# A change to a kernel

A Trainium2 kernel in Tile for eight cores. Each change is traced through the code before it is run; then its result is given, and at the end why.

## The inputs

From the reference program:

~~~python
kernel_name = 'mk_decoder_preln_d1_seqx_r4_526f86'
~~~

The reference program's inputs, by name, type and shape, before any split over the cores:

~~~text
x: bfloat16 [4, 512, 512]
ctx_2048: bfloat16 [4, 512, 512]
L0_attn_Wq: bfloat16 [512, 512]
L0_attn_Wk: bfloat16 [128, 512]
L0_attn_Wv: bfloat16 [128, 512]
L0_attn_Wo: bfloat16 [512, 512]
L0_ffn_w_gate: bfloat16 [2048, 512]
L0_ffn_w_up: bfloat16 [2048, 512]
L0_ffn_w_down: bfloat16 [512, 2048]
~~~

## The kernel

This version passes the check below.

~~~python
import numpy as np
from concourse import bass, mybir
from concourse.masks import make_identity
BF = mybir.dt.bfloat16
F32 = mybir.dt.float32
I8 = mybir.dt.int8
ACT = mybir.ActivationFunctionType
ALU = mybir.AluOpType
AX = mybir.AxisListType
GROUPS = [list(range(8))]
NEG = -1e30
MAGIC = 12582912.0
EPS = 1e-5
def input_shard_spec():
    c8 = ("core_a", "core_b", "hbm")
    return {
        "x": (("core_a", "core_b"), None, None),
        "ctx_2048": (("core_a", "core_b"), None, None),
        "L0_ffn_w_gate": (c8, None),
        "L0_ffn_w_up": (c8, None),
        "L0_ffn_w_down": (None, c8),
    }
def kernel(tc, ins, outs):
    nc = tc.nc
    out = outs[0]
    V, S, G, T_ = nc.vector, nc.scalar, nc.gpsimd, nc.tensor
    from contextlib import ExitStack
    with ExitStack() as es:
        cp = es.enter_context(tc.sbuf_pool(name="const", bufs=1))
        wk = es.enter_context(tc.sbuf_pool(name="work", bufs=2))
        w1 = es.enter_context(tc.sbuf_pool(name="work1", bufs=1))
        pp = es.enter_context(tc.sbuf_pool(name="probs", bufs=3))
        ps_x = es.enter_context(tc.psum_pool(name="ps_x", bufs=2))
        ps_s = es.enter_context(tc.psum_pool(name="ps_s", bufs=2))
        ps_o = es.enter_context(tc.psum_pool(name="ps_o", bufs=1))
        ps_m = es.enter_context(tc.psum_pool(name="ps_m", bufs=1))
        xn = cp.tile([128, 4, 512], BF, name="xn")
        for t in range(4):
            (nc.sync if t % 2 == 0 else nc.scalar).dma_start(
                out=xn[:, t], in_=ins["x"][0, t * 128:(t + 1) * 128, :])
        wnat = {}
        for n, q in (("L0_attn_Wq", nc.sync), ("L0_attn_Wk", nc.scalar), ("L0_attn_Wv", nc.scalar)):
            o = ins[n].shape[0]
            wnat[n] = cp.tile([128, o // 128, 512], BF, name=n)
            q.dma_start(out=wnat[n][:], in_=ins[n][:, :].rearrange("(t p) i -> p t i", p=128))
        fw = cp.tile([128, 3, 1024], BF, name="fw")
        nc.scalar.dma_start(out=fw[:, 0].rearrange("p (t i) -> p t i", t=2),
                            in_=ins["L0_ffn_w_gate"][:, :].rearrange("(t p) i -> p t i", p=128))
        nc.sync.dma_start(out=fw[:, 1].rearrange("p (t i) -> p t i", t=2),
                          in_=ins["L0_ffn_w_up"][:, :].rearrange("(t p) i -> p t i", p=128))
        nc.scalar.dma_start(out=fw[:, 2].rearrange("p (t i) -> p t i", t=4),
                            in_=ins["L0_ffn_w_down"][:, :].rearrange("(t p) i -> p t i", p=128))
        wo = cp.tile([128, 4, 512], BF, name="wo")
        nc.sync.dma_start(out=wo[:], in_=ins["L0_attn_Wo"][:, :].rearrange("(t p) i -> p t i", p=128))
        pid = nc.partition_id()
        par = pid % 2
        xo = cp.tile([128, 2, 512], BF, name="xo")
        co = cp.tile([128, 2, 512], BF, name="co")
        for dst, src in ((xo, ins["x"]), (co, ins["ctx_2048"])):
            v = src[0, :, :].rearrange("(t s w p) f -> s w p t f", t=2, s=2, w=2)
            for s in range(2):
                nc.sync.dma_start(out=dst[64 * s:64 * s + 64, :, :], in_=v[s, bass.ds(par, 1)])
        ident = cp.tile([128, 128], BF, name="ident")
        make_identity(nc, ident[:])
        ones = cp.tile([128, 128], F32, name="ones")
        G.memset(ones[:], 1.0)
        nhalf = cp.tile([128, 4], F32, name="nhalf")
        G.memset(nhalf[:], -0.5)
        ones_b = cp.tile([128, 128], BF, name="ones_b")
        G.memset(ones_b[:], 1.0)
        sel = cp.tile([128, 2, 4, 64], BF, name="sel")
        G.memset(sel[:], 0.0)
        big = cp.tile([128, 2, 192], BF, name="big")
        G.memset(big[:], 0.0)
        for i in range(4):
            v = sel[32 * i:32 * i + 32]
            G.affine_select(out=v, in_=v, compare_op=ALU.not_equal, fill=1.0, base=0,
                            pattern=[[-32, 2], [0, 4], [1, 64]], channel_multiplier=-1)
            v = big[32 * i:32 * i + 32]
            G.affine_select(out=v, in_=v, compare_op=ALU.is_ge, fill=NEG, base=64,
                            pattern=[[32, 2], [-1, 192]], channel_multiplier=1)
        mk = cp.tile([128, 2, 128], BF, name="mk")
        G.tensor_copy(mk[:], big[:, :, bass.ds(64 - par * 64, 128)])
        e16 = cp.tile([1, 4, 32], BF, name="e16")
        G.memset(e16[:], 0.0)
        G.memset(e16[:, :, 16:17], 1.0)
        onerow = cp.tile([1, 512], BF, name="onerow")
        G.memset(onerow[:], 1.0)
        mxh = [cp.tile([128, 2, 2, 2, 4, 32], BF, name="mxh%d" % T) for T in range(2)]
        for T in range(2):
            G.memset(mxh[T][:], 0.0)
        wqT = cp.tile([128, 4, 4, 8, 32], BF, name="wqT")
        V.memset(wqT[:], 0.0)
        wkT = cp.tile([128, 4, 8, 32], BF, name="wkT")
        V.memset(wkT[:], 0.0)
        vp = cp.tile([128, 4, 8, 17], BF, name="vp")
        G.memset(vp[:], 1.0)
        vT = cp.tile([128, 2, 4, 2, 65], BF, name="vT")
        G.memset(vT[:], 1.0)
        def layernorm_stats(src, n, tag):
            st = wk.tile([128, n, 6], F32, name="st" + tag)
            mv = wk.tile([128, n, 2], F32, name="mv" + tag)
            rs = wk.tile([128, n], F32, name="rs" + tag)
            for t in range(n):
                V.bn_stats(st[:, t], src(t))
                V.bn_aggr(mv[:, t], st[:, t])
            G.tensor_scalar(rs[:], mv[:, :, 1], EPS, None, ALU.add)
            G.tensor_tensor(rs[:], rs[:], nhalf[:, 0:n], ALU.pow)
            return mv, rs
        xl = cp.tile([128, 4, 512], BF, name="xl")
        xlT = cp.tile([128, 4, 512], BF, name="xlT")
        for t in range(4):
            mv, rs = layernorm_stats(lambda _: xn[:, t], 1, "a")
            V.tensor_scalar(xl[:, t], xn[:, t], mv[:, 0, 0:1], rs[:, 0:1], ALU.subtract, ALU.mult)
            pt = ps_x.tile([128, 4, 128], BF, name="x")
            for k in range(4):
                T_.transpose(pt[:, k], xl[:, t, k * 128:(k + 1) * 128], ident[:])
            V.tensor_copy(xlT[:, :, t * 128:(t + 1) * 128], pt[:])
        for k in range(4):
            pt = ps_x.tile([128, 4, 128], BF, name="x")
            for ob in range(4):
                T_.transpose(pt[:, ob], wnat["L0_attn_Wq"][:, ob, k * 128:(k + 1) * 128], ident[:])
            S.copy(wqT[:, k, :, :, 0:16].rearrange("p j g d -> p g j d"),
                          pt[:].rearrange("p b (g j d) -> p (b g) j d", g=2, j=4))
        pt = ps_x.tile([128, 4, 128], BF, name="x")
        for k in range(4):
            T_.transpose(pt[:, k], wnat["L0_attn_Wk"][:, 0, k * 128:(k + 1) * 128], ident[:])
        S.copy(wkT[:, :, :, 0:16], pt[:].rearrange("p k (g d) -> p k g d", d=16))
        wvT = cp.tile([128, 4, 128], BF, name="wvT")
        pt = ps_x.tile([128, 4, 128], BF, name="x")
        for k in range(4):
            T_.transpose(pt[:, k], wnat["L0_attn_Wv"][:, 0, k * 128:(k + 1) * 128], ident[:])
        S.copy(wvT[:], pt[:])
        qT = [cp.tile([128, 4, 4, 64], BF, name="qT%d" % s) for s in range(2)]
        kT = [cp.tile([128, 512], BF, name="kT%d" % s) for s in range(2)]
        own = xlT[:].rearrange("p k (t w q) -> p k t w q", t=4, w=2)
        for s in range(2):
            pm = ps_m.tile([128, 512], F32, name="mm")
            for k in range(4):
                T_.matmul(pm[:], wkT[:, k, 4 * s:4 * s + 4, :], xlT[:, k, :], start=(k == 0), stop=False)
            T_.matmul(pm[:], e16[:].rearrange("p c d -> p (c d)"), onerow[:], start=False, stop=True)
            S.copy(kT[s][:], pm[:])
            for jp in range(2):
                pm = ps_x.tile([128, 2, 4, 64], F32, name="x")
                for jj in range(2):
                    for k in range(4):
                        T_.matmul(pm[:, jj], wqT[:, k, 2 * jp + jj, 4 * s:4 * s + 4, :], own[:, k, :, bass.ds(par, 1), :],
                                  start=(k == 0), stop=(k == 3))
                (V.tensor_copy if jp else S.copy)(qT[s][:, :, 2 * jp:2 * jp + 2, :].rearrange("p t j q -> p j t q"), pm[:])
        pm = ps_m.tile([128, 4, 128], F32, name="mm")
        for t in range(4):
            for k in range(4):
                T_.matmul(pm[:, t], xlT[:, k, t * 128:(t + 1) * 128], wvT[:, k], start=(k == 0), stop=(k == 3))
        S.copy(vp[:, :, :, 0:16], pm[:].rearrange("p t (g d) -> p t g d", d=16))
        woT = cp.tile([128, 4, 512], BF, name="woT")
        for k in range(4):
            pt = ps_x.tile([128, 4, 128], BF, name="x")
            for ob in range(4):
                T_.transpose(pt[:, ob], wo[:, ob, k * 128:(k + 1) * 128], ident[:])
            S.copy(woT[:, k].rearrange("p (b o) -> p b o", b=4), pt[:])
        for T in range(2):
            pt = ps_x.tile([128, 4, 128], BF, name="x")
            for nb in range(4):
                T_.transpose(pt[:, nb], co[:, T, nb * 128:(nb + 1) * 128], ident[:])
            S.copy(vT[:, T, :, :, 0:64], pt[:].rearrange("p n (h c) -> p n h c", h=2))
        def max_pass(T, s):
            for t2 in range(2):
                t = 2 * T + t2
                W = (t + 1) * 128
                npk = 2 if t < 2 else 1
                for jp0 in range(0, 2, npk):
                    for c in range(4):
                        r = slice(32 * c, 32 * c + 32)
                        st = ps_x.tile([128, npk, W], F32, name="x")
                        for i in range(npk):
                            T_.matmul(st[:, i], qT[s][r, t, 2 * (jp0 + i):2 * (jp0 + i) + 2, :], kT[s][r, 0:W],
                                      start=True, stop=False)
                            for rb in range(2):
                                T_.matmul(st[:, i, W - 128:W], sel[r, rb, 0:2, :], mk[r, rb, :],
                                          start=False, stop=(rb == 1))
                        V.tensor_reduce(mxh[T][:, s, t2, jp0:jp0 + npk, c, 16], st[:], axis=AX.X, op=ALU.max, negate=True)
            q2 = wk.tile([128, 2, 4, 64], BF, name="q2_%d" % s)
            pt = ps_m.tile([128, 4, 128], BF, name="mm")
            for t2 in range(2):
                for jp in range(2):
                    T_.transpose(pt[:, t2 * 2 + jp], mxh[T][:, s, t2, jp].rearrange("p c d -> p (c d)"), ident[:])
            V.tensor_tensor(q2[:].rearrange("p t j q -> p (t j q)"), pt[:].rearrange("p a b -> p (a b)"),
                            qT[s][:, 2 * T:2 * T + 2].rearrange("p t j q -> p (t j q)"), ALU.add)
            return q2
        def exp_pass(T, s, q2, on):
            ot = ps_o.tile([128, 4, 4, 17], F32, name="o")
            first = True
            for c in range(4):
                g = 4 * s + c
                r = slice(32 * c, 32 * c + 32)
                prs = []
                for k0 in range(0, 2 * T + 2, 2):
                    st = ps_s.tile([128, 1024], F32, name="s")
                    pr = pp.tile([128, 1024], BF, name="p")
                    diag = k0 == 2 * T
                    q = q2[r].rearrange("p t j q -> p j t q")
                    T_.matmul(st[:, 0:512], kT[s][r, k0 * 128:(k0 + 1) * 128], q, start=True, stop=not diag)
                    if diag:
                        for rb in range(2):
                            T_.matmul(st[:, 0:512].rearrange("p (j t q) -> p j t q", j=4, t=2)[:, :, 0, :],
                                      mk[r, rb, :], sel[r, rb], start=False, stop=(rb == 1))
                        T_.matmul(st[:, 512:768], kT[s][r, (k0 + 1) * 128:(k0 + 2) * 128], q2[r, 1], start=True, stop=False)
                        for rb in range(2):
                            T_.matmul(st[:, 512:768], mk[r, rb, :], sel[r, rb], start=False, stop=(rb == 1))
                    else:
                        T_.matmul(st[:, 512:1024], kT[s][r, (k0 + 1) * 128:(k0 + 2) * 128], q, start=True, stop=True)
                    n = 768 if diag else 1024
                    S.activation(pr[:, 0:n], st[:, 0:n], ACT.Exp, scale=0.25)
                    prs.append(pr)
                for j in range(4):
                    for kt in range(2 * T + 1):
                        p0 = (kt % 2) * 512 + j * 128
                        T_.matmul(ot[:, c, j, :], prs[kt // 2][:, p0:p0 + 128], vp[:, kt, g, :],
                                  start=first, stop=False, skip_group_check=True)
                        first = False
                for j in range(4):
                    p0 = 512 + j * 64
                    T_.matmul(ot[64:128, c, j, :], prs[-1][:, p0:p0 + 64], vp[:, 2 * T + 1, g, :],
                              start=False, stop=True, skip_group_check=True)
            ov = ot[:].rearrange("p c j d -> p (c j) d")
            rr = wk.tile([128, 16], F32, name="rr")
            V.reciprocal(rr[:], ov[:, :, 16])
            V.tensor_tensor(on[:, s * 256:(s + 1) * 256].rearrange("p (a d) -> p a d", d=16), ov[:, :, 0:16],
                            rr[:].unsqueeze(2).to_broadcast([128, 16, 16]), ALU.mult)
        def attn_out(T, on):
            pt = ps_m.tile([128, 4, 128], BF, name="mm")
            for k in range(4):
                T_.transpose(pt[:, k], on[:, k * 128:(k + 1) * 128], ident[:])
            oT = wk.tile([128, 4, 128], BF, name="oT")
            S.copy(oT[:], pt[:])
            pm = ps_m.tile([128, 512], F32, name="mm")
            for k in range(4):
                T_.matmul(pm[:], oT[:, k], woT[:, k], start=(k == 0), stop=(k == 3))
            x2 = wk.tile([128, 512], F32, name="x2")
            V.tensor_tensor(x2[:], pm[:], xo[:, T], ALU.add)
            mv, rs = layernorm_stats(lambda _: x2[:], 1, "b")
            qx = wk.tile([128, 512], BF, name="qx")
            V.tensor_scalar(qx[:], x2[:], mv[:, 0, 0:1], rs[:, 0:1], ALU.subtract, ALU.mult)
            return x2, qx
        x3 = cp.tile([128, 2, 512], F32, name="x3")
        def xattn(T, x2, qx):
            rn = wk.tile([128, 4, 2, 64], BF, name="rn")
            dgs = []
            for hh in range(2):
                r = slice(64 * hh, 64 * hh + 64)
                nm = wk.tile([128, 4], F32, name="nm")
                dg = wk.tile([128, 4, 128], BF, name="dg")
                for mb in range(4):
                    st = ps_x.tile([128, 512], F32, name="x")
                    T_.matmul(st[:], qx[r, mb * 128:(mb + 1) * 128], co[r, T, :], start=True, stop=True)
                    V.tensor_reduce(nm[:, mb:mb + 1], st[:], axis=AX.X, op=ALU.max, negate=True)
                    G.tensor_scalar(dg[:, mb], ident[:], nm[:, mb:mb + 1], None, ALU.mult)
                dgs.append(dg)
            for hh in range(2):
                r = slice(64 * hh, 64 * hh + 64)
                dg = dgs[hh]
                prs = []
                for half in range(2):
                    st = ps_s.tile([128, 1024], F32, name="s")
                    pr = pp.tile([128, 1024], BF, name="p")
                    for n2 in range(2):
                        nb = 2 * half + n2
                        T_.matmul(st[:, n2 * 512:(n2 + 1) * 512], co[r, T, nb * 128:(nb + 1) * 128], qx[r, :],
                                  start=True, stop=False)
                    for n2 in range(2):
                        T_.matmul(st[:, n2 * 512:(n2 + 1) * 512], ones_b[:], dg[:], start=False, stop=True)
                    S.activation(pr[:], st[:], ACT.Exp, scale=0.125)
                    prs.append(pr)
                ot = ps_o.tile([128, 4, 65], F32, name="o")
                for mb in range(4):
                    for nb in range(4):
                        p0 = (nb % 2) * 512 + mb * 128
                        T_.matmul(ot[:, mb], prs[nb // 2][:, p0:p0 + 128], vT[:, T, nb, hh],
                                  start=(nb == 0), stop=(nb == 3))
                rx = wk.tile([128, 4], F32, name="rx")
                V.reciprocal(rx[:], ot[:, :, 64])
                V.tensor_tensor(rn[:, :, hh], ot[:, :, 0:64], rx[:].unsqueeze(2).to_broadcast([128, 4, 64]), ALU.mult)
            pt = ps_m.tile([128, 4, 128], BF, name="mm")
            for mb in range(4):
                T_.transpose(pt[:, mb], rn[:, mb].rearrange("p h c -> p (h c)"), ident[:])
            V.tensor_tensor(x3[:, T], x2[:], pt[:].rearrange("p a b -> p (a b)"), ALU.add)
        on0 = wk.tile([128, 512], BF, name="on")
        q2a = [max_pass(0, s) for s in range(2)]
        for s in range(2):
            exp_pass(0, s, q2a[s], on0)
        x20, qx0 = attn_out(0, on0)
        q2b0 = max_pass(1, 0)
        fwT = cp.tile([128, 3, 1024], BF, name="fwT")
        asum = cp.tile([128, 4], F32, name="asum")
        G.memset(asum[:], 0.0)
        junk = w1.tile([128, 1024], BF, name="junk")
        for m in range(3):
            S.activation(junk[:], fw[:, m], ACT.Abs, accum_out=asum[:, m:m + 1])
        pm = ps_m.tile([128, 4], F32, name="mm")
        T_.matmul(pm[:], ones[:], asum[:], start=True, stop=True)
        tot = cp.tile([128, 4], F32, name="tot")
        V.tensor_copy(tot[:], pm[:])
        tot_all = cp.tile([128, 8, 4], F32, name="tot_all")
        with tc.collective(replica_groups=GROUPS, shared_outs=[tot_all[:]], sems=1, stream="tot") as cc:
            (recv,) = cc.sems
            inc = cc.remote_dma_broadcast_einops(tot_all[:], tot[:], remote_sem=recv, repeat="R p f -> S p R f")
            cc.wait_inc(recv, inc, acquire=[tot_all[:]])
        wsc = cp.tile([128, 4], F32, name="wsc")
        V.tensor_reduce(wsc[:], tot_all[:].rearrange("p r f -> p f r"), axis=AX.X, op=ALU.add)
        V.tensor_scalar(wsc[:], wsc[:], 1.0 / 1048576.0, EPS, ALU.mult, ALU.add)
        thr = cp.tile([128, 2, 4], F32, name="thr")
        V.tensor_scalar(thr[:, 0], wsc[:], 0.5, None, ALU.mult)
        V.tensor_scalar(thr[:, 1], wsc[:], -0.5, None, ALU.mult)
        wq_all = cp.tile([128, 3, 8, 1024], BF, name="wq_all")
        wq_mine = cp.tile([128, 3, 1024], BF, name="wq_mine")
        for m in range(3):
            if m < 2:
                pt = ps_m.tile([128, 4, 2, 128], BF, name="mm")
                for k in range(4):
                    for ob in range(2):
                        T_.transpose(pt[:, k, ob], fw[:, m, ob * 512 + k * 128:ob * 512 + (k + 1) * 128], ident[:])
            else:
                pt = ps_m.tile([128, 2, 4, 128], BF, name="mm")
                for ii in range(2):
                    for ob in range(4):
                        T_.transpose(pt[:, ii, ob], fw[:, m, ob * 256 + ii * 128:ob * 256 + (ii + 1) * 128], ident[:])
            S.copy(fwT[:, m], pt[:].rearrange("p a b c -> p (a b c)"))
        for m in range(3):
            neg = w1.tile([128, 1024], BF, name="neg")
            V.tensor_scalar(neg[:], fwT[:, m], thr[:, 1, m:m + 1], None, ALU.is_lt)
            V.scalar_tensor_tensor(wq_mine[:, m], fwT[:, m], thr[:, 0, m:m + 1], neg[:], ALU.is_gt, ALU.subtract)
            with tc.collective(replica_groups=GROUPS, shared_outs=[wq_all[:, m]], sems=1, stream="w%d" % m) as cc:
                (recv,) = cc.sems
                inc = cc.remote_dma_broadcast_einops(wq_all[:, m], wq_mine[:, m], remote_sem=recv,
                                                     repeat="R p f -> S p R f")
                cc.wait_inc(recv, inc, acquire=[wq_all[:, m]])
        xattn(0, x20, qx0)
        q2b1 = max_pass(1, 1)
        on1 = wk.tile([128, 512], BF, name="on")
        exp_pass(1, 0, q2b0, on1)
        exp_pass(1, 1, q2b1, on1)
        x21, qx1 = attn_out(1, on1)
        xattn(1, x21, qx1)
        for T in range(2):
            mv, rs = layernorm_stats(lambda _: x3[:, T], 1, "c")
            xl3 = wk.tile([128, 512], F32, name="xl3")
            V.tensor_scalar(xl3[:], x3[:, T], mv[:, 0, 0:1], rs[:, 0:1], ALU.subtract, ALU.mult)
            sc = wk.tile([128, 8], F32, name="sc")
            V.tensor_reduce(sc[:, 0:1], xl3[:], axis=AX.X, op=ALU.max, apply_absolute_value=True)
            V.tensor_scalar(sc[:, 1:2], sc[:, 0:1], 1.0 / 127.0, EPS, ALU.mult, ALU.add)
            V.reciprocal(sc[:, 2:3], sc[:, 1:2])
            xq8 = wk.tile([128, 512], I8, name="xq8")
            xq = wk.tile([128, 512], BF, name="xq")
            V.tensor_scalar(xq8[:], xl3[:], sc[:, 2:3], None, ALU.mult)
            V.tensor_copy(xq[:], xq8[:])
            V.tensor_scalar(sc[:, 3:4], sc[:, 1:2], wsc[:, 0:1], 0.5, ALU.mult, ALU.mult)
            V.scalar_tensor_tensor(sc[:, 4:5], sc[:, 1:2], wsc[:, 1:2], sc[:, 3:4], ALU.mult, ALU.mult)
            pt = ps_m.tile([128, 4, 128], BF, name="mm")
            for k in range(4):
                T_.transpose(pt[:, k], xq[:, k * 128:(k + 1) * 128], ident[:])
            xqT = wk.tile([128, 4, 128], BF, name="xqT")
            S.copy(xqT[:], pt[:])
            h = wk.tile([128, 4, 512], BF, name="h")
            am = wk.tile([128, 4], F32, name="am")
            for oc in range(4):
                gu = []
                for m in range(2):
                    if T == 0:
                        st = ps_x.tile([128, 512], F32, name="x")
                    elif m == 0:
                        st2 = ps_s.tile([128, 2, 512], F32, name="s")
                        st = st2[:, 0]
                    else:
                        st = st2[:, 1]
                    w = wq_all[:, m].rearrange("p r (k o) -> p k r o", k=4)
                    for k in range(4):
                        T_.matmul(st[:], xqT[:, k], w[:, k, 2 * oc:2 * oc + 2, :], start=(k == 0), stop=(k == 3))
                    gu.append(st)
                th = wk.tile([128, 512], F32, name="th")
                S.activation(th[:], gu[0][:], ACT.Tanh, scale=sc[:, 3:4])
                a = wk.tile([128, 512], F32, name="a")
                V.scalar_tensor_tensor(a[:], th[:], 1.0, gu[0][:], ALU.add, ALU.mult)
                V.scalar_tensor_tensor(h[:, oc], a[:], sc[:, 4:5], gu[1][:], ALU.mult, ALU.mult)
                V.tensor_reduce(am[:, oc:oc + 1], h[:, oc], axis=AX.X, op=ALU.max, apply_absolute_value=True)
            V.tensor_reduce(sc[:, 5:6], am[:], axis=AX.X, op=ALU.max)
            V.tensor_scalar(sc[:, 6:7], sc[:, 5:6], 1.0 / 127.0, EPS, ALU.mult, ALU.add)
            V.reciprocal(sc[:, 7:8], sc[:, 6:7])
            dsc = wk.tile([128, 1], F32, name="dsc")
            V.tensor_scalar(dsc[:], sc[:, 6:7], wsc[:, 2:3], None, ALU.mult)
            hqT = wk.tile([128, 16, 128], BF, name="hqT")
            pm = ps_o.tile([128, 512], F32, name="o")
            for oc in range(4):
                h8 = wk.tile([128, 512], I8, name="h8")
                hq = wk.tile([128, 512], BF, name="hq")
                V.tensor_scalar(h8[:], h[:, oc], sc[:, 7:8], None, ALU.mult)
                (G if oc % 2 else V).tensor_copy(hq[:], h8[:])
                pt = ps_m.tile([128, 4, 128], BF, name="mm")
                for k in range(4):
                    T_.transpose(pt[:, k], hq[:, k * 128:(k + 1) * 128], ident[:])
                S.copy(hqT[:, oc * 4:oc * 4 + 4], pt[:])
                for i in range(oc * 4, oc * 4 + 4):
                    T_.matmul(pm[:], hqT[:, i], wq_all[:, 2, i // 2, (i % 2) * 512:(i % 2) * 512 + 512],
                              start=(i == 0), stop=(i == 15))
            y = wk.tile([128, 512], BF, name="y")
            V.scalar_tensor_tensor(y[:], pm[:], dsc[:], x3[:, T], ALU.mult, ALU.add)
            ya = w1.tile([128, 8, 512], BF, name="ya")
            with tc.collective(replica_groups=GROUPS, shared_outs=[ya[:]], sems=1, stream="y%d" % T) as cc:
                (recv,) = cc.sems
                inc = cc.remote_dma_broadcast_einops(ya[:], y[:], remote_sem=recv, repeat="R p f -> S p R f")
                cc.wait_inc(recv, inc, acquire=[ya[:]])
            ov = out[:, :, :].rearrange("b (t s w p) f -> t s p b w f", t=2, s=2, w=2)
            yv = ya[:].rearrange("p (b w) f -> p b w f", w=2)
            for s in range(2):
                for w in range(2):
                    (nc.sync if s == 0 else nc.scalar).dma_start(out=ov[T, s][:, :, w, :],
                                                                 in_=yv[64 * s:64 * s + 64, :, w, :])
~~~

## The check

Each version is built for the chip and then run in the instruction-level simulator with its race detector on. The run must end, and the outputs must be finite and agree with the reference within bounds. A version can fail by a data race, a semaphore race, a deadlock, NaN or inf, wrong values, a read of memory that it has not written, or a refusal by the build. The simulator fills memory that was never written with NaN and refuses most reads of bytes that still belong to an earlier tile. Tile gives a tile its slot at its first write; tiles of one tag take their slots in the order in which the code first writes them, while other ready work may be reordered; a deadlock over slots is found when the kernel is built. The race detector takes semaphore waits and drains, with what follows from them, as order. Queue order serves between TensorE's matmuls and transposes, except in the row-tile case below; on another engine it does not order a compute instruction's write after an earlier compute instruction's read, whatever the distance. It also counts as data races, when nothing orders them, two engines on one PSUM bank and 32-partition quadrant, reads included; two matmuls from different row tiles of one tiling mode into one bank and quadrant; and two Pool instructions in which different Q7 cores both read or both write the same 16 partitions, the cores being counted from each operand's start partition. A wait on an engine's compute instruction covers its earlier compute instructions. Most reads of SBUF or PSUM bytes last written under another tensor's name are refused, padding included.

## Change 1, to the kernel above

~~~diff
--- before.py
+++ after.py
@@ -29,9 +29,9 @@
         cp = es.enter_context(tc.sbuf_pool(name="const", bufs=1))
         wk = es.enter_context(tc.sbuf_pool(name="work", bufs=2))
         w1 = es.enter_context(tc.sbuf_pool(name="work1", bufs=1))
-        pp = es.enter_context(tc.sbuf_pool(name="probs", bufs=3))
-        ps_x = es.enter_context(tc.psum_pool(name="ps_x", bufs=2))
-        ps_s = es.enter_context(tc.psum_pool(name="ps_s", bufs=2))
+        pp = es.enter_context(tc.sbuf_pool(name="probs", bufs=8))
+        ps_x = es.enter_context(tc.psum_pool(name="ps_x", bufs=3))
+        ps_s = es.enter_context(tc.psum_pool(name="ps_s", bufs=3))
         ps_o = es.enter_context(tc.psum_pool(name="ps_o", bufs=1))
         ps_m = es.enter_context(tc.psum_pool(name="ps_m", bufs=1))
         xn = cp.tile([128, 4, 512], BF, name="xn")
@@ -62,41 +62,26 @@
                 nc.sync.dma_start(out=dst[64 * s:64 * s + 64, :, :], in_=v[s, bass.ds(par, 1)])
         ident = cp.tile([128, 128], BF, name="ident")
         make_identity(nc, ident[:])
-        ones = cp.tile([128, 128], F32, name="ones")
-        G.memset(ones[:], 1.0)
         nhalf = cp.tile([128, 4], F32, name="nhalf")
         G.memset(nhalf[:], -0.5)
+        wqT = cp.tile([128, 4, 4, 8, 32], BF, name="wqT")
+        V.memset(wqT[:].rearrange("p k j g d -> p (k j g d)").bitcast(F32), 0.0)
+        wkT = cp.tile([128, 4, 8, 32], BF, name="wkT")
+        V.memset(wkT[:].rearrange("p k g d -> p (k g d)").bitcast(F32), 0.0)
+        ones = cp.tile([128, 128], F32, name="ones")
+        V.memset(ones[:], 1.0)
         ones_b = cp.tile([128, 128], BF, name="ones_b")
-        G.memset(ones_b[:], 1.0)
-        sel = cp.tile([128, 2, 4, 64], BF, name="sel")
-        G.memset(sel[:], 0.0)
+        V.memset(ones_b[:], 1.0)
+        d32 = cp.tile([128, 32], BF, name="d32")
+        G.tensor_tensor(d32[:], ident[:, 0:32], ident[:, 32:64], ALU.add)
+        G.tensor_tensor(d32[:], d32[:], ident[:, 64:96], ALU.add)
+        G.tensor_tensor(d32[:], d32[:], ident[:, 96:128], ALU.add)
         big = cp.tile([128, 2, 192], BF, name="big")
-        G.memset(big[:], 0.0)
+        G.memset(big[:].rearrange("p a b -> p (a b)").bitcast(F32), 0.0)
         for i in range(4):
-            v = sel[32 * i:32 * i + 32]
-            G.affine_select(out=v, in_=v, compare_op=ALU.not_equal, fill=1.0, base=0,
-                            pattern=[[-32, 2], [0, 4], [1, 64]], channel_multiplier=-1)
             v = big[32 * i:32 * i + 32]
             G.affine_select(out=v, in_=v, compare_op=ALU.is_ge, fill=NEG, base=64,
                             pattern=[[32, 2], [-1, 192]], channel_multiplier=1)
-        mk = cp.tile([128, 2, 128], BF, name="mk")
-        G.tensor_copy(mk[:], big[:, :, bass.ds(64 - par * 64, 128)])
-        e16 = cp.tile([1, 4, 32], BF, name="e16")
-        G.memset(e16[:], 0.0)
-        G.memset(e16[:, :, 16:17], 1.0)
-        onerow = cp.tile([1, 512], BF, name="onerow")
-        G.memset(onerow[:], 1.0)
-        mxh = [cp.tile([128, 2, 2, 2, 4, 32], BF, name="mxh%d" % T) for T in range(2)]
-        for T in range(2):
-            G.memset(mxh[T][:], 0.0)
-        wqT = cp.tile([128, 4, 4, 8, 32], BF, name="wqT")
-        V.memset(wqT[:], 0.0)
-        wkT = cp.tile([128, 4, 8, 32], BF, name="wkT")
-        V.memset(wkT[:], 0.0)
-        vp = cp.tile([128, 4, 8, 17], BF, name="vp")
-        G.memset(vp[:], 1.0)
-        vT = cp.tile([128, 2, 4, 2, 65], BF, name="vT")
-        G.memset(vT[:], 1.0)
         def layernorm_stats(src, n, tag):
             st = wk.tile([128, n, 6], F32, name="st" + tag)
             mv = wk.tile([128, n, 2], F32, name="mv" + tag)
@@ -109,13 +94,25 @@
             return mv, rs
         xl = cp.tile([128, 4, 512], BF, name="xl")
         xlT = cp.tile([128, 4, 512], BF, name="xlT")
-        for t in range(4):
-            mv, rs = layernorm_stats(lambda _: xn[:, t], 1, "a")
-            V.tensor_scalar(xl[:, t], xn[:, t], mv[:, 0, 0:1], rs[:, 0:1], ALU.subtract, ALU.mult)
-            pt = ps_x.tile([128, 4, 128], BF, name="x")
-            for k in range(4):
-                T_.transpose(pt[:, k], xl[:, t, k * 128:(k + 1) * 128], ident[:])
-            V.tensor_copy(xlT[:, :, t * 128:(t + 1) * 128], pt[:])
+        e16 = cp.tile([1, 4, 32], BF, name="e16")
+        onerow = cp.tile([1, 512], BF, name="onerow")
+        mv, rs = layernorm_stats(lambda t: xn[:, t], 4, "a")
+        sel = cp.tile([128, 2, 4, 64], BF, name="sel")
+        G.memset(sel[:].rearrange("p a b c -> p (a b c)").bitcast(F32), 0.0)
+        for rb in range(2):
+            G.tensor_copy(sel[:, rb, :, 32 * rb:32 * rb + 32], d32[:].unsqueeze(1).to_broadcast([128, 4, 32]))
+        mk = cp.tile([128, 2, 128], BF, name="mk")
+        G.tensor_copy(mk[:], big[:, :, bass.ds(64 - par * 64, 128)])
+        G.memset(e16[:], 0.0)
+        G.memset(e16[:, :, 16:17], 1.0)
+        G.memset(onerow[:], 1.0)
+        mxh = [cp.tile([128, 2, 2, 2, 4, 32], BF, name="mxh%d" % T) for T in range(2)]
+        for T in range(2):
+            G.memset(mxh[T][:].rearrange("p a b c d e -> p (a b c d e)").bitcast(F32), 0.0)
+        vp = cp.tile([128, 4, 8, 17], BF, name="vp")
+        G.memset(vp[:, :, :, 16:17], 1.0)
+        vT = cp.tile([128, 2, 4, 2, 65], BF, name="vT")
+        G.memset(vT[:, :, :, :, 64:65], 1.0)
         for k in range(4):
             pt = ps_x.tile([128, 4, 128], BF, name="x")
             for ob in range(4):
@@ -131,6 +128,12 @@
         for k in range(4):
             T_.transpose(pt[:, k], wnat["L0_attn_Wv"][:, 0, k * 128:(k + 1) * 128], ident[:])
         S.copy(wvT[:], pt[:])
+        for t in range(4):
+            V.tensor_scalar(xl[:, t], xn[:, t], mv[:, t, 0:1], rs[:, t:t + 1], ALU.subtract, ALU.mult)
+            pt = ps_s.tile([128, 4, 128], BF, name="s")
+            for k in range(4):
+                T_.transpose(pt[:, k], xl[:, t, k * 128:(k + 1) * 128], ident[:])
+            V.tensor_copy(xlT[:, :, t * 128:(t + 1) * 128], pt[:])
         qT = [cp.tile([128, 4, 4, 64], BF, name="qT%d" % s) for s in range(2)]
         kT = [cp.tile([128, 512], BF, name="kT%d" % s) for s in range(2)]
         own = xlT[:].rearrange("p k (t w q) -> p k t w q", t=4, w=2)
@@ -169,16 +172,21 @@
                 W = (t + 1) * 128
                 npk = 2 if t < 2 else 1
                 for jp0 in range(0, 2, npk):
-                    for c in range(4):
-                        r = slice(32 * c, 32 * c + 32)
-                        st = ps_x.tile([128, npk, W], F32, name="x")
+                    for c0 in range(0, 4, 2):
+                        sts = [ps_x.tile([128, npk, W], F32, name="x") for _ in range(2)]
                         for i in range(npk):
-                            T_.matmul(st[:, i], qT[s][r, t, 2 * (jp0 + i):2 * (jp0 + i) + 2, :], kT[s][r, 0:W],
-                                      start=True, stop=False)
+                            for c in (c0, c0 + 1):
+                                r = slice(32 * c, 32 * c + 32)
+                                T_.matmul(sts[c - c0][:, i], qT[s][r, t, 2 * (jp0 + i):2 * (jp0 + i) + 2, :],
+                                          kT[s][r, 0:W], start=True, stop=False)
                             for rb in range(2):
-                                T_.matmul(st[:, i, W - 128:W], sel[r, rb, 0:2, :], mk[r, rb, :],
-                                          start=False, stop=(rb == 1))
-                        V.tensor_reduce(mxh[T][:, s, t2, jp0:jp0 + npk, c, 16], st[:], axis=AX.X, op=ALU.max, negate=True)
+                                for c in (c0, c0 + 1):
+                                    r = slice(32 * c, 32 * c + 32)
+                                    T_.matmul(sts[c - c0][:, i, W - 128:W], sel[r, rb, 0:2, :], mk[r, rb, :],
+                                              start=False, stop=(rb == 1))
+                        for c in (c0, c0 + 1):
+                            V.tensor_reduce(mxh[T][:, s, t2, jp0:jp0 + npk, c, 16], sts[c - c0][:], axis=AX.X,
+                                            op=ALU.max, negate=True)
             q2 = wk.tile([128, 2, 4, 64], BF, name="q2_%d" % s)
             pt = ps_m.tile([128, 4, 128], BF, name="mm")
             for t2 in range(2):
@@ -189,39 +197,52 @@
             return q2
         def exp_pass(T, s, q2, on):
             ot = ps_o.tile([128, 4, 4, 17], F32, name="o")
-            first = True
-            for c in range(4):
-                g = 4 * s + c
-                r = slice(32 * c, 32 * c + 32)
-                prs = []
-                for k0 in range(0, 2 * T + 2, 2):
-                    st = ps_s.tile([128, 1024], F32, name="s")
-                    pr = pp.tile([128, 1024], BF, name="p")
-                    diag = k0 == 2 * T
-                    q = q2[r].rearrange("p t j q -> p j t q")
-                    T_.matmul(st[:, 0:512], kT[s][r, k0 * 128:(k0 + 1) * 128], q, start=True, stop=not diag)
-                    if diag:
-                        for rb in range(2):
-                            T_.matmul(st[:, 0:512].rearrange("p (j t q) -> p j t q", j=4, t=2)[:, :, 0, :],
-                                      mk[r, rb, :], sel[r, rb], start=False, stop=(rb == 1))
-                        T_.matmul(st[:, 512:768], kT[s][r, (k0 + 1) * 128:(k0 + 2) * 128], q2[r, 1], start=True, stop=False)
-                        for rb in range(2):
-                            T_.matmul(st[:, 512:768], mk[r, rb, :], sel[r, rb], start=False, stop=(rb == 1))
+            state = {"first": True}
+            last = 2 * T + 1
+            def pv(k, cs, prs):
+                for c in cs:
+                    g = 4 * s + c
+                    for j in range(4):
+                        if k < last:
+                            T_.matmul(ot[:, c, j, :], prs[c - cs[0]][:, j * 128:j * 128 + 128], vp[:, k, g, :],
+                                      start=state["first"], stop=False, skip_group_check=True)
+                        else:
+                            p0 = (c - cs[0]) * 256 + j * 64
+                            T_.matmul(ot[64:128, c, j, :], prs[0][:, p0:p0 + 64], vp[:, k, g, :],
+                                      start=False, stop=True, skip_group_check=True)
+                        state["first"] = False
+            pend = []
+            for k in range(2 * T + 2):
+                for c0 in range(0, 4, 2):
+                    cs = (c0, c0 + 1)
+                    rr = [slice(32 * c, 32 * c + 32) for c in cs]
+                    ks = slice(k * 128, (k + 1) * 128)
+                    if k < last:
+                        sts = [ps_s.tile([128, 4, 2, 64], F32, name="s") for _ in cs]
+                        for st, r in zip(sts, rr):
+                            T_.matmul(st[:], kT[s][r, ks], q2[r].rearrange("p t j q -> p j t q"),
+                                      start=True, stop=(k < last - 1))
+                        if k == last - 1:
+                            for rb in range(2):
+                                for st, r in zip(sts, rr):
+                                    T_.matmul(st[:, :, 0, :], mk[r, rb, :], sel[r, rb], start=False, stop=(rb == 1))
                     else:
-                        T_.matmul(st[:, 512:1024], kT[s][r, (k0 + 1) * 128:(k0 + 2) * 128], q, start=True, stop=True)
-                    n = 768 if diag else 1024
-                    S.activation(pr[:, 0:n], st[:, 0:n], ACT.Exp, scale=0.25)
-                    prs.append(pr)
-                for j in range(4):
-                    for kt in range(2 * T + 1):
-                        p0 = (kt % 2) * 512 + j * 128
-                        T_.matmul(ot[:, c, j, :], prs[kt // 2][:, p0:p0 + 128], vp[:, kt, g, :],
-                                  start=first, stop=False, skip_group_check=True)
-                        first = False
-                for j in range(4):
-                    p0 = 512 + j * 64
-                    T_.matmul(ot[64:128, c, j, :], prs[-1][:, p0:p0 + 64], vp[:, 2 * T + 1, g, :],
-                              start=False, stop=True, skip_group_check=True)
+                        st = ps_s.tile([128, 2, 4, 64], F32, name="s")
+                        sts = [st]
+                        for i, r in enumerate(rr):
+                            T_.matmul(st[:, i], kT[s][r, ks], q2[r, 1], start=True, stop=False)
+                            for rb in range(2):
+                                T_.matmul(st[:, i], mk[r, rb, :], sel[r, rb], start=False, stop=(rb == 1))
+                    prs = []
+                    for st in sts:
+                        pr = pp.tile([128, 512], BF, name="p")
+                        S.activation(pr[:], st[:].rearrange("p a b c -> p (a b c)"), ACT.Exp, scale=0.25)
+                        prs.append(pr)
+                    pend.append((k, cs, prs))
+                    if len(pend) > 2:
+                        pv(*pend.pop(0))
+            for p in pend:
+                pv(*p)
             ov = ot[:].rearrange("p c j d -> p (c j) d")
             rr = wk.tile([128, 16], F32, name="rr")
             V.reciprocal(rr[:], ov[:, :, 16])
@@ -254,28 +275,23 @@
                     st = ps_x.tile([128, 512], F32, name="x")
                     T_.matmul(st[:], qx[r, mb * 128:(mb + 1) * 128], co[r, T, :], start=True, stop=True)
                     V.tensor_reduce(nm[:, mb:mb + 1], st[:], axis=AX.X, op=ALU.max, negate=True)
-                    G.tensor_scalar(dg[:, mb], ident[:], nm[:, mb:mb + 1], None, ALU.mult)
+                    V.tensor_scalar(dg[:, mb], ident[:], nm[:, mb:mb + 1], None, ALU.mult)
                 dgs.append(dg)
             for hh in range(2):
                 r = slice(64 * hh, 64 * hh + 64)
                 dg = dgs[hh]
                 prs = []
-                for half in range(2):
-                    st = ps_s.tile([128, 1024], F32, name="s")
-                    pr = pp.tile([128, 1024], BF, name="p")
-                    for n2 in range(2):
-                        nb = 2 * half + n2
-                        T_.matmul(st[:, n2 * 512:(n2 + 1) * 512], co[r, T, nb * 128:(nb + 1) * 128], qx[r, :],
-                                  start=True, stop=False)
-                    for n2 in range(2):
-                        T_.matmul(st[:, n2 * 512:(n2 + 1) * 512], ones_b[:], dg[:], start=False, stop=True)
+                for nb in range(4):
+                    st = ps_s.tile([128, 512], F32, name="s")
+                    pr = pp.tile([128, 512], BF, name="p")
+                    T_.matmul(st[:], co[r, T, nb * 128:(nb + 1) * 128], qx[r, :], start=True, stop=False)
+                    T_.matmul(st[:], ones_b[:], dg[:], start=False, stop=True)
                     S.activation(pr[:], st[:], ACT.Exp, scale=0.125)
                     prs.append(pr)
                 ot = ps_o.tile([128, 4, 65], F32, name="o")
                 for mb in range(4):
                     for nb in range(4):
-                        p0 = (nb % 2) * 512 + mb * 128
-                        T_.matmul(ot[:, mb], prs[nb // 2][:, p0:p0 + 128], vT[:, T, nb, hh],
+                        T_.matmul(ot[:, mb], prs[nb][:, mb * 128:mb * 128 + 128], vT[:, T, nb, hh],
                                   start=(nb == 0), stop=(nb == 3))
                 rx = wk.tile([128, 4], F32, name="rx")
                 V.reciprocal(rx[:], ot[:, :, 64])
@@ -284,12 +300,6 @@
             for mb in range(4):
                 T_.transpose(pt[:, mb], rn[:, mb].rearrange("p h c -> p (h c)"), ident[:])
             V.tensor_tensor(x3[:, T], x2[:], pt[:].rearrange("p a b -> p (a b)"), ALU.add)
-        on0 = wk.tile([128, 512], BF, name="on")
-        q2a = [max_pass(0, s) for s in range(2)]
-        for s in range(2):
-            exp_pass(0, s, q2a[s], on0)
-        x20, qx0 = attn_out(0, on0)
-        q2b0 = max_pass(1, 0)
         fwT = cp.tile([128, 3, 1024], BF, name="fwT")
         asum = cp.tile([128, 4], F32, name="asum")
         G.memset(asum[:], 0.0)
@@ -305,6 +315,10 @@
             (recv,) = cc.sems
             inc = cc.remote_dma_broadcast_einops(tot_all[:], tot[:], remote_sem=recv, repeat="R p f -> S p R f")
             cc.wait_inc(recv, inc, acquire=[tot_all[:]])
+        on0 = wk.tile([128, 512], BF, name="on")
+        q2a = [max_pass(0, s) for s in range(2)]
+        for s in range(2):
+            exp_pass(0, s, q2a[s], on0)
         wsc = cp.tile([128, 4], F32, name="wsc")
         V.tensor_reduce(wsc[:], tot_all[:].rearrange("p r f -> p f r"), axis=AX.X, op=ALU.add)
         V.tensor_scalar(wsc[:], wsc[:], 1.0 / 1048576.0, EPS, ALU.mult, ALU.add)
@@ -327,18 +341,21 @@
             S.copy(fwT[:, m], pt[:].rearrange("p a b c -> p (a b c)"))
         for m in range(3):
             neg = w1.tile([128, 1024], BF, name="neg")
+            pos = w1.tile([128, 1024], BF, name="pos")
             V.tensor_scalar(neg[:], fwT[:, m], thr[:, 1, m:m + 1], None, ALU.is_lt)
-            V.scalar_tensor_tensor(wq_mine[:, m], fwT[:, m], thr[:, 0, m:m + 1], neg[:], ALU.is_gt, ALU.subtract)
+            V.tensor_scalar(pos[:], fwT[:, m], thr[:, 0, m:m + 1], None, ALU.is_gt)
+            V.tensor_tensor(wq_mine[:, m], pos[:], neg[:], ALU.subtract)
             with tc.collective(replica_groups=GROUPS, shared_outs=[wq_all[:, m]], sems=1, stream="w%d" % m) as cc:
                 (recv,) = cc.sems
                 inc = cc.remote_dma_broadcast_einops(wq_all[:, m], wq_mine[:, m], remote_sem=recv,
                                                      repeat="R p f -> S p R f")
                 cc.wait_inc(recv, inc, acquire=[wq_all[:, m]])
+        on1 = wk.tile([128, 512], BF, name="on")
+        q2b = [max_pass(1, s) for s in range(2)]
+        for s in range(2):
+            exp_pass(1, s, q2b[s], on1)
+        x20, qx0 = attn_out(0, on0)
         xattn(0, x20, qx0)
-        q2b1 = max_pass(1, 1)
-        on1 = wk.tile([128, 512], BF, name="on")
-        exp_pass(1, 0, q2b0, on1)
-        exp_pass(1, 1, q2b1, on1)
         x21, qx1 = attn_out(1, on1)
         xattn(1, x21, qx1)
         for T in range(2):
@@ -365,13 +382,7 @@
             for oc in range(4):
                 gu = []
                 for m in range(2):
-                    if T == 0:
-                        st = ps_x.tile([128, 512], F32, name="x")
-                    elif m == 0:
-                        st2 = ps_s.tile([128, 2, 512], F32, name="s")
-                        st = st2[:, 0]
-                    else:
-                        st = st2[:, 1]
+                    st = (ps_s if m else ps_x).tile([128, 512], F32, name="s" if m else "x")
                     w = wq_all[:, m].rearrange("p r (k o) -> p k r o", k=4)
                     for k in range(4):
                         T_.matmul(st[:], xqT[:, k], w[:, k, 2 * oc:2 * oc + 2, :], start=(k == 0), stop=(k == 3))
~~~

### Trace

1. Diff in order.
- Pools: `probs` goes from 3 to 8 buffers, `ps_x` and `ps_s` from 2 to 3.
- Constants: memsets move to VectorE or become F32 views. `d32` is new, and `sel` is built from it. `vp` and `vT` get memsets only on the ones column.
- Layer norm: one call with n=4. The xl transposes move to tag "s".
- `max_pass`: row tiles c0 and c0+1 are interleaved over two "x" tiles.
- `exp_pass`: one bank per tile, pairs of c, a `pend` queue of three, and a shared tile for the last key block.
- `xattn`: `dg` on VectorE, 512-wide tiles.
- Order: the totals come first, and `attn_out(0)` moves after the second `exp_pass`.
- Quantization: a new `pos` in `work1`. FFN: one "x" and one "s" tile per oc.

2. PSUM space. The largest "x" tile is `[128, 2, 4, 64]` F32, 2048 bytes, or npk·W = 2·256 F32, also 2048. For t=2 and t=3, npk=1 and W is 384 and 512. "s" is 512 F32, "o" at most 512 F32, and "mm" `[128, 4, 2, 128]` BF is 2048. That makes 3+3+1+1 = 8 banks, exactly the eight available.

3. SBUF space. Growth is small, but is the total near the limit? The language rounds a tile to 32 bytes per partition.
- const: xn 4096, Wq 4096, Wk and Wv 2048, fw 6144, wo 4096, xo and co 4096 give 24576.
- ident 256, nhalf 32, wqT 8192, wkT 2048, ones 512, ones_b 256, d32 64, big 768 bring it to 36704.
- xl and xlT 8192, e16 256, onerow 1024, sel 1024, mk 512, mxh 4096, vp 1088, vT 2080, wvT 1024 bring it to 56000.
- qT 4096, kT 2048, woT 4096, x3 4096, fwT 6144 bring it to 76480.
- asum, tot, tot_all, wsc, thr add 256; wq_all 49152 and wq_mine 6144 make 132032.

4. work, per buffer. Statistics: a 160, b 96, c 96 = 352. Then q2_0 and q2_1 2048, rr 64, oT 1024, x2 2048, qx 1024, rn 1024, nm 32, dg 1024, rx 32, on 1024 bring 9696. xl3 2048, sc 32, xq8 512, xq 1024, xqT 1024, h 4096, am 32 bring 18464. th 2048, a 2048, dsc 32, hqT 4096, h8 512, hq 1024, y 1024 bring 29248. Two buffers: 58496.

5. work1: junk 2048, neg 2048, pos 2048, ya 8192 = 14336. probs: 8 × 1024 = 8192. Sum: 132032 + 58496 + 14336 + 8192 = 213056. The Trainium skill's SBUF page gives 224 KiB active less 16 KiB scratch, about 208 KiB, or 212992 bytes. The sum is 64 bytes over. All pools sit in one `ExitStack`, so none is released early. The earlier version held 2048 less in probs, 2048 less without pos, 64 less without d32 and 128 less in the statistics: 208768, which fits. Without rounding, the new sum would be 212576, which fits by 416 bytes. The overflow therefore rests on the 32-byte rounding and on the limit being no larger than 208 KiB.

6. Slots. `max_pass` holds 2 of 3 "x" slots. `exp_pass` holds 2 of 3 "s" slots. `pend` reaches three entries, at most 6 "p" tiles, before `pv(*pend.pop(0))`; the limit is 8. `xattn` holds 4 per head. `on0` and `on1` live together in two buffers, and each q2 tag also has two. No slot cycle appears.

7. Constants. `d32` sums four 32-column blocks of the identity, so d32[p, f] is 1 where f = p mod 32. The copy to columns 32rb..32rb+31 gives ones at q = 32rb + p mod 32, which is what the removed select gave. The columns of `vp` and `vT` outside the ones are written by `S.copy` before use. F32 zero views cover even element counts (4096, 1024, 384, 512, 1024), so all bytes are written.

8. `max_pass` row tiles. For c0=0, `sts[0]` receives only rows 0–31 and `sts[1]` only rows 32–63. Each tile is its own bank, so different row tiles never meet in one bank while it is live. A slot's reuse waits for its `tensor_reduce`. This closes.

9. `exp_pass`, T=0: last=1. At k=0, two tiles and two banks, with one row tile in each. At k=1 the code takes `st = ps_s.tile([128, 2, 4, 64], F32, name="s")`, one 2048-byte bank. For i=0, `T_.matmul(st[:, i], kT[s][r, ks], q2[r, 1], ...)` and two mask matmuls use rows 0–31. For i=1, the same three use rows 32–63. The stationary operand has 128 columns, so both write all four quadrants of that bank.

10. Does anything order the i=0 mask matmul and the i=1 score matmul? Both are TensorE instructions. The PSUM page of the Trainium skill says different row tiles may not access one bank at the same time, and software must synchronise them. Only queue order stands here, and it does not serve across row tiles. Both are 32-row tiles of one mode. For c0=2 the pair is rows 64–95 and 96–127; at T=1 it recurs at k=3. This is a data race whenever the program runs.

11. Accumulation flags. In that tile i=1's start clears i=0's bits after i=0 has finished, so in-order values would hold. In `ot`, only the first matmul of the pass starts; the later ones overwrite where bits are clear and then add. k=0 covers all partitions before the 64–127 block. This closes.

12. The rest. `pos` minus `neg` gives the same ternary values. `V.tensor_scalar` on `dg` takes SBUF operands and a per-partition F32 scalar, which is legal. The FFN's "x" and "s" tiles are separate banks and are read before reuse. The moved collective of totals keeps its own semaphore and `wait_inc`.

13. Weighing. Two faults stand. The build comes first: with rounded tiles the SBUF request is 213056 against about 208 KiB, so the likely first failure is a refusal for space. If the allocator is slightly more generous, the shared tile at k == last is reported as a data race on its first use. A pass is very unlikely; the forecast is a build refusal, with the row-tile race close behind.

Verdict before the run: the build refuses it (chance of passing: 3 in 100).

### Result

The version was refused by the build.

~~~text
ValueError: Not enough space for pool "probs" with 8 kb per partition, max_allocated=0 in MemoryType.SB. There was 7.78125 kb per partition left
Pool allocated at kernel.py:37
~~~

## Trying a fix

Step 5 found the space fault: eight 1024-byte "probs" buffers are the 8 kb requested; 7.78125 kb is 7968 bytes, so the excess is 224, not 64. Seven suffice by step 6. Steps 9 and 10 found the hidden row-tile race; each row tile gets its own "s" tile.

~~~diff
--- before.py
+++ after.py
@@ -30,5 +30,5 @@
         wk = es.enter_context(tc.sbuf_pool(name="work", bufs=2))
         w1 = es.enter_context(tc.sbuf_pool(name="work1", bufs=1))
-        pp = es.enter_context(tc.sbuf_pool(name="probs", bufs=8))
+        pp = es.enter_context(tc.sbuf_pool(name="probs", bufs=7))
         ps_x = es.enter_context(tc.psum_pool(name="ps_x", bufs=3))
         ps_s = es.enter_context(tc.psum_pool(name="ps_s", bufs=3))
@@ -208,6 +208,5 @@
                                       start=state["first"], stop=False, skip_group_check=True)
                         else:
-                            p0 = (c - cs[0]) * 256 + j * 64
-                            T_.matmul(ot[64:128, c, j, :], prs[0][:, p0:p0 + 64], vp[:, k, g, :],
+                            T_.matmul(ot[64:128, c, j, :], prs[c - cs[0]][:, j * 64:j * 64 + 64], vp[:, k, g, :],
                                       start=False, stop=True, skip_group_check=True)
                         state["first"] = False
@@ -228,14 +227,14 @@
                                     T_.matmul(st[:, :, 0, :], mk[r, rb, :], sel[r, rb], start=False, stop=(rb == 1))
                     else:
-                        st = ps_s.tile([128, 2, 4, 64], F32, name="s")
-                        sts = [st]
-                        for i, r in enumerate(rr):
-                            T_.matmul(st[:, i], kT[s][r, ks], q2[r, 1], start=True, stop=False)
+                        sts = [ps_s.tile([128, 1, 4, 64], F32, name="s") for _ in cs]
+                        for st, r in zip(sts, rr):
+                            T_.matmul(st[:, 0], kT[s][r, ks], q2[r, 1], start=True, stop=False)
                             for rb in range(2):
-                                T_.matmul(st[:, i], mk[r, rb, :], sel[r, rb], start=False, stop=(rb == 1))
+                                T_.matmul(st[:, 0], mk[r, rb, :], sel[r, rb], start=False, stop=(rb == 1))
+                    n = 512 if k < last else 256
                     prs = []
                     for st in sts:
                         pr = pp.tile([128, 512], BF, name="p")
-                        S.activation(pr[:], st[:].rearrange("p a b c -> p (a b c)"), ACT.Exp, scale=0.25)
+                        S.activation(pr[:, 0:n], st[:].rearrange("p a b c -> p (a b c)"), ACT.Exp, scale=0.25)
                         prs.append(pr)
                     pend.append((k, cs, prs))
~~~

Seven buffers take 7168 of the 7968 bytes left. Three `pend` entries now hold six "p" tiles, so one slot stays spare. The last key block holds two of three "s" banks, each written by one row tile, and only the 256 written columns of each "p" tile are read. Bank count stays eight. The remaining risk is a fault elsewhere in the reordered code that the refusal hid. Chance of passing: 80 in 100.

The patched version passed the check.

The run confirms that the version fits and that nothing else fails the check; the patched version was not run on a chip. The patch cures the space fault. No run reported the row-tile race, so that hunk is not proven by itself. It gives up one "probs" buffer, the shared last-block tile and its single activation. Space could also come from `pos` in `work1`.

## Why change 1 failed

All pools open in one `ExitStack`, so their SBUF requests add up, and the last SBUF pool must fit in what the earlier ones leave. The usable total comes from the Trainium skill's SBUF page. Change 1 added 4288 bytes: 2048 in `probs`, 2048 for `pos`, 64 for `d32` and 128 for the statistics. Before it, 4064 bytes were spare, reckoned from the message and with the bytes outside the printed tiles taken as unchanged.

On a chip. The build refuses this version, so no program exists and nothing reaches a chip.

The trace in hindsight. The forecast was right, and by the right cause. Steps 3 to 5 decided it: their byte sum, recounted, holds at 213056.

Step 5 is false in "64 bytes over", as the first try says. The printed tiles do not account for the other 160 bytes, so the step had only a thin margin. It is also false in "212576, which fits by 416 bytes": rounding adds 64 bytes in `const` and 2 × 212 in `work`, so the unrounded sum is 212568, under the usable limit of about 212,800 by a few hundred bytes.

The row-tile race of steps 9 and 10 was never reported, since the build stopped first. The patched version does not have it: each c gets its own `[128, 1, 4, 64]` tile.

To carry over. When a change raises a pool's `bufs` and adds tiles elsewhere in a kernel whose SBUF is nearly full, sum every pool per partition with 32-byte rounding, against the usable limit rather than the active size. Treat a margin of a few hundred bytes as undecided, since the printed tiles may not be all that is allocated.
